# A change to a kernel

A Trainium2 kernel in raw Bass. Each change is traced through the code before it is run; then its result is given, and at the end why.

## The inputs

From the reference program:

~~~python
kernel_name = 'mk_xattn_ffn_d2_seqx_r4_5add20'
~~~

The reference program's inputs, by name, type and shape:

~~~text
x: float32 [4, 512, 256]
ctx_1024: float32 [4, 512, 256]
L0_xattn_W_diff: float32 [256, 256]
L0_xattn_b_diff: float32 [256]
L0_xattn_ln_g: float32 [256]
L0_xattn_ln_b: float32 [256]
L0_xattn_W1: float32 [1024, 256]
L0_xattn_b1: float32 [1024]
L0_xattn_W2: float32 [256, 1024]
L0_xattn_b2: float32 [256]
L0_ffn_W_in: float32 [256, 256]
L0_ffn_b_in: float32 [256]
L0_ffn_W_gate: float32 [256, 8]
L0_ffn_b_gate: float32 [8]
L0_ffn_W1: float32 [8, 256, 1024]
L0_ffn_b1: float32 [8, 1024]
L0_ffn_W2: float32 [8, 1024, 256]
L0_ffn_b2: float32 [8, 256]
L0_ffn_W_out: float32 [256, 256]
L0_ffn_b_out: float32 [256]
L1_xattn_Wq: float32 [256, 256]
L1_xattn_bq: float32 [256]
L1_xattn_Wk: float32 [256, 256]
L1_xattn_bk: float32 [256]
L1_xattn_Wv: float32 [256, 256]
L1_xattn_bv: float32 [256]
L1_xattn_Wo: float32 [256, 256]
L1_xattn_bo: float32 [256]
L1_ffn_w_red: float32 [256, 16]
L1_ffn_wg: float32 [8, 16]
L1_ffn_W1: float32 [8, 256, 512]
L1_ffn_b1: float32 [8, 512]
L1_ffn_W2: float32 [8, 512, 256]
L1_ffn_b2: float32 [8, 256]
~~~

## The kernel

This version passes the check below. Parts that the changes do not touch are left out, as marked.

~~~python
import numpy as np
import concourse.bass as bass
from concourse import mybir
from contextlib import ExitStack
from itertools import islice
F32 = mybir.dt.float32
F32R = mybir.dt.float32r
F16 = mybir.dt.float16
I32 = mybir.dt.int32
U32 = mybir.dt.uint32
ALU = mybir.AluOpType
ACT = mybir.ActivationFunctionType
AX = mybir.AxisListType
NB, TB, P, D = 4, 4, 128, 256
NT = NB * TB
S = 512
E = 8
TOK = 128
N0 = (2 * NT * P + E * (TOK - 1)) // TOK
N1 = (NT * P + E * (TOK - 1)) // TOK
H0, H1 = 1024, 512
NH, HD = 16, 16
WS = 64.0
K = 1024
# ... lines 25 to 31 left out
    def wait_ge(self, sem, value):
        if value > self.seen.get(sem.name, 0):
            self.eng.wait_ge(sem, value)
            self.seen[sem.name] = value
class Steps:
    def __init__(self, sem):
        self.sem, self.n, self.last = sem, {}, None
    def up(self, name):
        self.n[name] = self.n.get(name, 0) + 1
        self.last = (self.sem(name), self.n[name])
        return self.sem(name), 1
# ... lines 43 to 45 left out
        self.mm, self.ev, self.before = (full, use), (out, use), (out, use - 1)
# ... lines 47 to 60 left out
def weave(*gens):
    gens = [g for g in gens if g is not None]
    while gens:
        for g in list(gens):
            if next(g, gens) is gens:
# ... lines 66 to 84 left out
class Zone:
    def __init__(self, nc, start, length):
        self.nc, self.start, self.end, self.at = nc, start, start + length, start
    def __call__(self, name, *shape, dt=F32):
        t = self.nc.alloc_sbuf_tensor_at(name, list(shape), dt, offset=self.at)
        n = 2 if dt == F16 else 4
        for s in shape[1:]:
            n *= s
        self.at += n + (-n) % 32
        assert self.at <= self.end, (name, shape, self.at - self.end)
        return t
def build(nc, a, out):
    ctx = ExitStack()
    with ctx:
        sems = {}
        def sem(name):
            if name not in sems:
                sems[name] = ctx.enter_context(nc.semaphore("s_" + name))
            return sems[name]
        b0 = nc.sbuf_base + (-nc.sbuf_base) % 64
        PZ = Zone(nc, b0, 40 * K)
        WA = Zone(nc, PZ.end, 20 * K)
        SZ = Zone(nc, WA.end, 19 * K)
        MZ = Zone(nc, SZ.end, 128 * K)
        assert MZ.end <= nc.sbuf_usable_end
# ... lines 110 to 113 left out
        bgate = PZ("bgate", 128, E)
# ... lines 115 to 118 left out
        Wg = PZ("Wg", 128, 2, E)
# ... lines 120 to 123 left out
        pp, b1m = PZ("pp", 128, 16), PZ("b1m", 128, 64)
        U, ones = PZ("U", 128, 128), PZ("ones", 128, 128)
        io8, ioj = PZ("io8", 128, E), PZ("ioj", 128, 32)
# ... lines 127 to 131 left out
        tei0 = [PZ(f"tei0_{i}", 1, N0) for i in range(3)]
# ... lines 133 to 135 left out
        LNZ = Zone(nc, SZ.start + 16 * K, 3 * K)
# ... lines 137 to 141 left out
        tv, trash = TZ("tv", 128, 2, NT), TZ("trash", 128, N0)
        prow, qrow, qmask = TZ("prow", 128, 8), TZ("qrow", 128, 4), TZ("qmask", 128, 2, E)
        gi0, di0, gi1, di1 = (TZ(n, 128, k) for n, k in (("gi0", N0), ("di0", N0), ("gi1", N1), ("di1", N1)))
        TQ, TC, LQ, LC = (MZ(n, 128, 4, D) for n in ("TQ", "TC", "LQ", "LC"))
        DT = [MZ(f"DT{i}", 128, 2, S) for i in range(2)]
        LT = [MZ(f"LT{i}", 128, 2, S) for i in range(2)]
        ET = [MZ(f"ET{i}", 128, 4, S) for i in range(2)]
        CT = [MZ(f"CT{i}", 128, 4, D + 1) for i in range(2)]
        UB = [MZ(f"UB{i}", 128, D) for i in range(2)]
        UT = [MZ(f"UT{i}", 128, 2, 128) for i in range(2)]
        UZ = MZ("UZ", 128, 4, D)
        XB = MZ("XB", 128, 4, D)
        stage = [MZ.at + 4 * K, MZ.at + 8 * K, MZ.at + 12 * K]
        Q = [MZ(f"Q{i}", 128, 4, D) for i in range(3)]
        HT = [MZ(f"HT{i}", 128, 2, 2, S, dt=F16) for i in range(2)]
        gt_at = MZ.at
        G32 = [MZ(f"G32_{i}", 128, S) for i in range(2)]
        GT = [MZ(f"GT{i}", 128, 2, S, dt=F16) for i in range(8)]
        FZ = Zone(nc, MZ.at, MZ.end - MZ.at)
        gz = Zone(nc, gt_at, 40 * K)
        KVC = [gz(f"KVC{i}", 128, 2, S) for i in range(2)]
        KHL = [gz(f"KHL{i}", 128, 2, S, dt=F32R) for i in range(2)]
        VAB = gz("VAB", 128, 4, NH, 32)
        SR0 = [gz(f"SR0_{i}", 128, CH) for i in range(3)]
        SR = [FZ(f"SR{i}", 128, CH) for i in range(4)]
        SRS = [nc.alloc_sbuf_tensor_at(f"SRs{i}", [128, CH], F32, offset=o) for i, o in enumerate(stage)]
        lgz, top, idxu = FZ("lgz", 128, NT, E), FZ("top", 128, NT, 8), FZ("idxu", 128, NT, 8)
        lnm = [stats(FZ, f"m{i}", 4) for i in range(2)]
        XZ = Zone(nc, SZ.start, 16 * K)
        XN = XZ("XN", 128, 4, D)
        XTH = XZ("XTH", 128, 4, D)
        HL = XZ("HL", 128, 4, 2 * D, dt=F16)
        b2m0 = nc.alloc_sbuf_tensor_at("b2m0", [128, E * D], F32, offset=WA.start)
        SRW = [nc.alloc_sbuf_tensor_at(f"SRW{i}", [128, CH], F32, offset=WA.start + 4 * i * K) for i in range(3)]
        class Experts:
            def __init__(self, L, starts, hc, n, func, b1, b2, te, rings):
                self.L, self.hc, self.n, self.func, self.b1, self.b2, self.te = L, hc, n, func, b1, b2, te
# ... lines 179 to 187 stand in the diff
                self.ob = [rings(f"ob{L}_{i}", 128, D) for i in range(3)]
                self.m32 = [rings(f"m32_{L}_{i}", 128, 4, TOK) for i in range(2)]
                self.mh = [rings(f"mh{L}_{i}", 128, 4, TOK, dt=F16) for i in range(k)]
                self.ml = [rings(f"ml{L}_{i}", 128, 4, TOK, dt=F16) for i in range(k)]
                self.rows = nc.dram_tensor(f"rows{L}", (NT * P, 2 * D), F16, kind="Internal").ap()
                self.outs = nc.dram_tensor(f"outs{L}", (2 * NT * P + n * TOK, D), F32, kind="Internal").ap()
        class Split2:
            def __init__(self, *zones):
                self.zones = zones
            def __call__(self, name, *shape, dt=F32):
                n = 2 if dt == F16 else 4
                for s in shape[1:]:
# ... lines 200 to 206 stand in the diff
                self.L, self.ns, self.n, self.te, self.gi, self.di = L, ns, n, te, gi, di
                self.idxf = small(f"idxf{L}", 128, ns, 4)
                self.O, self.tmp = small(f"O{L}", 128, ns, 4, E), small(f"tmp{L}", 128, ns, 4, E)
                self.M, self.Mc, self.ms = small(f"M{L}", 128, 4, E, dt=F16), small(f"Mc{L}", 128, E, dt=F16), small(f"ms{L}", 128, E)
                self.rank, self.ri, self.kk, self.rl = (small(f"{x}{L}", 128, ns, 4) for x in ("rank", "ri", "kk", "rl"))
                self.rf, self.qf = small(f"rf{L}", 128, ns, 4), small(f"qf{L}", 128, ns, 4)
                self.cnt, self.tiles, self.be, self.b2 = (small(f"cnt{L}", 128, E), small(f"tiles{L}", 128, E), small(f"be{L}", 128, 2, E),
                                                          small(f"b2_{L}", 128, 2))
                self.sel, self.le, self.V = small(f"sel{L}", 128, n, dt=F16), small(f"le{L}", 128, n, dt=F16), small(f"V{L}", 128, 128, dt=F16)
                self.a1, self.a2, self.a3 = (small(f"a{i}_{L}", 128, n) for i in range(3))
                self.Q, self.R = big(f"Qh{L}", 128, ns * 4, 128, dt=F16), big(f"Rh{L}", 128, ns * 4, 128, dt=F16)
        R0 = Routing(0, 2, N0, FZ, XZ, tei0, gi0, di0)
        GB = [nc.alloc_sbuf_tensor_at(f"GB{b}", [128, 4, 2, D], F32, offset=MZ.start + (32 + 8 * b if b < 2 else 96 + 8 * b) * K) for b in range(NB)]
        cz = Split2(Zone(nc, WA.start, 18 * K), Zone(nc, SZ.start, 16 * K))
        MO = [cz(f"MO{i}", 128, 4, D) for i in range(2)]
        MT = [cz(f"MT{i}", 128, 2, S) for i in range(2)]
        AT = Zone(nc, MZ.start, 128 * K)
# ... lines 224 to 226 left out
        EZ = Split2(Zone(nc, WA.start, 18 * K), Zone(nc, SZ.start, 16 * K))
        EX = [EZ(f"EX{i}", 128, 2, S) for i in range(8)]
        LZ = Zone(nc, bin_off, K)
        ln3 = [stats(LZ, "a0", 4), stats(LZ, "a1", 12)]
        shift = [LZ("shift0", 128, 4), LZ("shift1", 128, 12)]
        MT_off, QHL_off, CX_off = WA.start + 18 * K, AT.at, AT.at + 4 * K
# ... lines 233 to 237 left out
        last_zone = AT.at
        MTR = nc.alloc_sbuf_tensor_at("MTR", [128, S], F32R, offset=MT_off)
        AZ = Zone(nc, SZ.start + 16 * K, 3 * K)
# ... lines 241 to 243 left out
        kd = nc.dram_tensor("kd", (NB, 2, 128, 2, S), F32, kind="Internal").ap()
        qd = nc.dram_tensor("qd", (NB, 2, 128, 2, S), F32, kind="Internal").ap()
        md = nc.dram_tensor("md", (NB, NH, S), F32, kind="Internal").ap()
        vd = nc.dram_tensor("vd", (NB, 128, 4, NH, 32), F32, kind="Internal").ap()
        BZ = Zone(nc, bc_off, 5 * K)
        b1m1, wgT, wgt = BZ("b1m1", 128, 32), BZ("wgT", 16, E), BZ("wgt", E, 64)
        lgz1, top1, idxu1 = BZ("lgz1", 128, NT, E), BZ("top1", 128, NT, 8), BZ("idxu1", 128, NT, 8)
        scr = BZ("scr", 128, NT)
        tei1 = [BZ(f"tei1_{i}", 1, N1) for i in range(3)]
        exz = BZ("exz", 128, NT, E)
        lng1 = [stats(BZ, f"g{i}", 4) for i in range(2)]
        HZ1 = Zone(nc, MZ.start + 16 * K, 16 * K)
        HL1 = HZ1("HL1", 128, 4, 2 * D, dt=F16)
        R1 = Routing(1, 1, N1, HZ1, HZ1, tei1, gi1, di1)
        VA_off = MZ.start + 80 * K
        SR1 = [nc.alloc_sbuf_tensor_at(f"SR1_{i}", [128, CH], F32, offset=VA_off + 4 * K * i) for i in range(2)]
        SR2 = [nc.alloc_sbuf_tensor_at(f"SR2_{i}", [128, CH], F32, offset=VA_off + 4 * K * i) for i in range(4)]
        XT1 = nc.alloc_sbuf_tensor_at("XT1", [128, 2, S], F32, offset=QHL_off)
# ... lines 262 to 268 stand in the diff
        bank_ap |= {"p0": PB[0][:, :], "p2": PB[1][:, :]}
        xv = a["x"].rearrange("b (t p) d -> b p t d", p=128)
        cv = a["ctx_1024"].rearrange("b (t p) d -> b p t d", p=128)
        ov = out.rearrange("b (t p) d -> p (b t) d", p=128)
        ring_of, uses = {}, {}
        for name, ids, total in (
                ("T", [0, 1], 14 * NB), ("S", [2, 3, 4], 14 * NB), ("Y", [5, 6, 7], 23 * NB + 3),
                ("eX0", [0, 1], N0), ("eU0", [2, 3, 4], 2 * N0), ("eD0", [5, 6, 7], N0), ("cT", [4, 5], 2 * NB), ("cY", [6, 7], 4 * NB),
                ("M", ["p0", "p2"], (32 + 2 + 4 + 3 + 6) * NB + 7 * (NB - 1) + 1), ("S2", [4, 5, 6], 64 * NB), ("o", [7], 4 * NB), ("R", [4, 5, 6, 7], 7 + 2),
                ("eX1", [0, 1], N1), ("eU1", [2, 3, 4], N1), ("eD1", [5, 6, 7], N1)):
            ring_of[name] = ids, [uses.get(BANK[i], 0) for i in ids], total
            for k, i in enumerate(ids):
                uses[BANK[i]] = uses.get(BANK[i], 0) + (total + len(ids) - 1 - k) // len(ids)
        def ring(name):
            return Ring(bank_ap, sem, *ring_of[name])
# ... lines 284 to 293 stand in the diff
                      m=(blocks(E0.w1h, E0.w1l, a["w1m0"]), SR + SRS, turn(8, 4) + [4, 5, 6, 0, 1, 2, 3, 4]),
                      p=(blocks(E0.w2h, E0.w2l, a["w2m0"]), SRW + SR[1:], [0, 1, 2, 3, 4, 5, 0, 1, 2, 4, 5, 0, 1, 2, 0, 1]),
                      n=(blocks(E1.w1h, E1.w1l, a["w1m1"]), SR1, turn(8, 2)), o=(blocks(E1.w2h, E1.w2l, a["w2m1"]), SR2, turn(8, 4)))
        chunk_dma, chunk_at, slot_of, loaded_chunks, split_chunks = {}, {}, {}, {}, 0
        for tag in "ampno":
            chunks, _, turns = splits[tag]
            chunk_at[tag] = split_chunks
            for i in range(len(chunks)):
                slot = slot_of[tag, i] = ("p" if tag == "p" else "w") + str(turns[i])
                loaded_chunks[slot] = loaded_chunks.get(slot, 0) + 16
                chunk_dma[tag, i] = (sem("d_" + slot), loaded_chunks[slot])
            split_chunks += len(chunks)
        def hi_token(tag, i):
            return sem("w_hi"), chunk_at[tag] + i + 1
        def lo_token(tag, i=-1):
            return sem("w_lo"), chunk_at[tag] + (i if i >= 0 else len(splits[tag][0]) - 1) + 1
        def tile_dma(what, L, j):
            k = 4 if what == "x" else 3
            return sem(f"d_e{what}{j % k}"), 16 * (j // k + 1 + (0, (N0 + k - 1 - j % k) // k)[L])
# ... lines 313 to 325 left out
        def order(p):
# ... lines 327 to 351 left out
            ex = p["experts"](E0)
# ... lines 353 to 391 left out
            ex = p["experts"](E1)
# ... lines 393 to 396 left out
        def sync_program(sync):
# ... lines 398 to 400 left out
            def load(name, o, i):
                n[name] = n.get(name, 0) + 16
                return sync.dma_start(o, i).then_inc(sem("d_" + name), 16)
# ... lines 404 to 421 left out
            def loads2():
# ... lines 423 to 430 left out
                load("wb", b1m[:, :], a["b1m0"])
# ... lines 432 to 434 left out
                load(f"c{b % 2}", CT[b % 2][:, :, 0:D], cv[b])
                yield from pause(16)
            def kv(b):
                yield from pause(6)
                if b + 2 < NB:
                    kv_load(b + 2)
            def split(tag):
                chunks, ring, turns = splits[tag]
                def fetch(i):
                    if tag == "m" and i == 8:
                        w.wait_ge(sem("h_lo"), NB)
                        w.wait_ge(sem("x1"), NB - 1)
                    if tag == "p" and i == 3:
                        w.wait_ge(*lo_token("m"))
                    if turns[i] in turns[:i]:
# ... lines 450 to 456 stand in the diff
                if tag == "p":
                    w.wait_ge(sem("x1"), NB)
                if tag == "n":
                    w.wait_ge(bO.banks[0][2], bO.base[0] + 4 * (NB - 1))
                if tag == "o":
                    w.wait_ge(bO.banks[0][2], bO.base[0] + 4 * NB)
                for i in range(ahead):
                    fetch(i)
                yield
                for i in range(len(chunks)):
                    yield
                    if i + ahead < len(chunks):
                        fetch(i + ahead)
                    yield
            def experts(M):
                yield
                if M.L == 0:
                    w.wait_ge(*lo_token("p"))
                    load("b2", b2m0[:, :], a["L0_ffn_b2"].rearrange("e d -> (e d)").partition_broadcast(128))
            def combine(b):
                all_out(w, E0)
                for s in range(2):
                    r0 = (s * NT + 4 * b) * P
                    load(f"g{b}", GB[b][:, :, s, :], E0.outs[r0:r0 + S].rearrange("(t p) d -> p t d", p=128))
# ... lines 481 to 491 left out
            def load_half(b, half):
# ... lines 493 to 498 left out
                sv = kd[b].rearrange("q (j r b) c n -> j q r (b c) n", j=2, r=16)
                for j in range(2):
                    for g, x in enumerate((0, 1, 0)):
                        r0 = 64 * j + 16 * g
                        load(f"ks{b % 2}{half}", KS[b % 2][r0:r0 + 16, sl, :].bitcast(F32), sv[j, x][:, sl])
# ... lines 504 to 517 left out
            def maxima(b, ahead=None):
                for half in range(2):
                    for t in range(4):
                        if ahead is not None and (half, t) == (1, 3):
# ... lines 522 to 533 left out
            def attend_loads():
                w.wait_ge(sem("xo"), NB)
                load("we", b1m1[:, :], a["b1m1"])
# ... lines 537 to 566 left out
            def attend_done():
                w.wait_ge(*lo_token("n"))
                w.wait_ge(bO.banks[0][2], bO.base[0] + 4 * NB)
                load("b2", b2m1[:, :], a["L1_ffn_b2"].rearrange("e d -> (e d)").partition_broadcast(128))
            def finish():
                all_out(w, E1)
                for b in range(NB):
                    load(f"g{b}", GB1[b][:, :, :], E1.outs[b * S:b * S + S].rearrange("(t p) d -> p t d", p=128))
# ... lines 575 to 583 left out
        def tensor_program(pe):
# ... lines 585 to 588 left out
            def transpose4(r, tiles):
                k = r.take()
                w.wait_ge(*k.before)
                for i, t in enumerate(tiles):
                    ins = pe.transpose(k.ap[0:t.shape[1], i * 128:(i + 1) * 128], t, ident[:, :])
# ... lines 594 to 649 left out
            def mlp(b):
                w.wait_ge(sem("h_hi"), b + 1)
                w.wait_ge(sem("h_lo"), b + 1)
                w.wait_ge(*lo_token("a", 1))
                for hc in range(8):
# ... lines 655 to 657 left out
                    for n, (wt, i, c) in enumerate(seq):
                        off = c * H0 + hc * 128
                        ins = pe.matmul(k.ap, wt[:, off:off + 128], HT[b % 2][:, i, c, :], start=n == 0, stop=n == 5)
                    ins.then_inc(k.full, 1)
                    yield
                w.wait_ge(*lo_token("a"))
                for t in range(4):
                    k = Y.take()
                    w.wait_ge(*k.before)
                    for hc in range(8):
                        w.wait_ge(sem("g_lo"), 8 * b + hc + 1)
                        for n, (i, x) in enumerate(((0, 0), (0, 1), (1, 0))):
                            ins = pe.matmul(k.ap[:, 0:D], GT[hc][:, i, t * 128:(t + 1) * 128], W2x[x][:, hc * D:(hc + 1) * D],
                                            start=hc == 0 and n == 0, stop=hc == 7 and n == 2)
# ... lines 672 to 674 left out
            def project(r, src, wi, c):
                k = r.take()
                w.wait_ge(*k.before)
                for kk in range(2):
                    ins = pe.matmul(k.ap[:, 0:S], Wqkv[:, wi, kk, c * 128:(c + 1) * 128], src[:, kk, :], start=kk == 0, stop=kk == 1)
# ... lines 680 to 693 left out
            def moe_pre(b):
# ... lines 695 to 717 left out
                for t in range(4):
                    for c in range(2):
                        ins = pe.matmul(k.ap[:, t * E:(t + 1) * E], xt[:, c, t * 128:(t + 1) * 128], Wg[:, c, :], start=c == 0, stop=c == 1)
# ... lines 721 to 734 left out
            def ranks(r, b, y):
# ... lines 736 to 739 left out
                for t in range(4):
                    c = slice(t * E, (t + 1) * E)
# ... lines 742 to 745 left out
                for t in range(4):
                    pe.matmul(k.ap[:, 4 * E:5 * E], oh[:, :], r.M[:, t, :], start=t == 0, stop=False)
                pe.matmul(k.ap[:, 4 * E:5 * E], oh[:, :], r.Mc[:, :], start=False, stop=True).then_inc(k.full, 1)
# ... lines 749 to 757 left out
            def route(r):
                if r is R1:
                    for x in (S2, o):
                        x.rest(w)
                y = Y if r is R0 else R
# ... lines 763 to 770 left out
            def experts(M):
                L, hc_n = M.L, M.hc
# ... lines 773 to 775 left out
                def load(j):
                    k = eX.take()
                    w.wait_ge(*k.before)
                    w.wait_ge(sem("idh"), 1)
                    w.wait_ge(*tile_dma("x", L, j))
                    kh = k.ap.bitcast(F16).rearrange("p (c n) -> p c n", c=8)
                    for c in range(4):
                        ins = pe.transpose(kh[:, c, :], M.xr[j % 4][:, c * 128:(c + 1) * 128], identh[:, :])
                    ins.then_inc(k.full, 1)
                    return k
                def up(j):
                    if j == 0:
                        w.wait_ge(*lo_token("mn"[L]))
                    w.wait_ge(*kx[j].ev)
                    for hc in range(hc_n):
                        if hc % 4 == 0:
                            k = eU.take()
                            w.wait_ge(*k.before)
                        hi, lo = M.w1h[hc::hc_n], M.w1l[hc::hc_n]
                        seq = [(hi[0], 0), (hi[1], 1), (hi[0], 2), (hi[1], 3), (lo[0], 0), (lo[1], 1)]
                        h4 = hc % 4
                        for i, (wt, xc) in enumerate(seq):
                            ins = pe.matmul(k.ap[:, h4 * TOK:(h4 + 1) * TOK], wt[:, bass.ds(regs[j], 128)], M.xt[j % 2][:, xc, :],
                                            start=i == 0, stop=i == 5)
                        if h4 == 3:
                            ins.then_inc(k.full, 1)
                        yield
                def down(j):
                    if j == 0:
                        w.wait_ge(*lo_token("po"[L]))
                    k = eD.take()
                    w.wait_ge(*k.before)
                    for hc in range(hc_n):
# ... lines 809 to 817 stand in the diff
                kx = {j: load(j) for j in range(2)}
                w.wait_ge(*te_at[L])
                regs = [pe.value_load(M.te[0][0:1, j:j + 1].bitcast(I32), min_val=0, max_val=(E - 1) * 128) for j in range(M.n)]
                yield
                lag = LAG[L]
                for j in range(M.n + lag):
                    ups = up(j) if j < M.n else nothing()
                    downs = down(j - lag) if j >= lag else nothing()
                    next(ups, None)
                    weave(ups, downs)
                    if j + 2 < M.n:
                        kx[j + 2] = load(j + 2)
                if L == 0:
                    for x in (eX, eU, eD):
                        x.rest(w)
            def combine(b):
# ... lines 834 to 941 left out
            def wg_norm():
# ... lines 943 to 945 left out
                pe.transpose(k.ap[0:16, 0:E], wgt[:, 32:48], ident[0:E, 0:E]).then_inc(k.full, 1)
            def gate(b):
# ... lines 948 to 963 left out
                for t in range(4):
                    ins = pe.matmul(k.ap[:, t * E:(t + 1) * E], XR1[:, t * 128:(t + 1) * 128], wgT[:, :], start=True, stop=True)
# ... lines 966 to 976 left out
        def scalar_program(act):
# ... lines 978 to 982 left out
            def read_out(r, dst, f=ACT.Copy, view=lambda x: x, **kw):
# ... lines 984 to 986 left out
            def pre(b):
# ... lines 988 to 1000 left out
                for src, dst, o in ((TQ, LQ, 0), (TC, LC, 4)):
                    for t in range(4):
                        ins = act.activation(dst[:, t, :], src[:, t, :], ACT.Ln, scale=rr8[i][:, 8 + o + t:9 + o + t],
# ... lines 1004 to 1012 left out
            def s_exp(b):
                for mc in range(4):
                    read_out(Sx, ET[b % 2][:, mc, :], ACT.Exp, scale=-1.0 / 16)
# ... lines 1016 to 1028 left out
            def mlp(b):
                if b == 0:
# ... lines 1031 to 1033 left out
                    w.wait_ge(*lo_token("a"))
                for hc in range(8):
                    w.wait_ge(sem("g_lo"), max(8 * b + hc - 1, 0))
                    read_out(Sx, G32[hc % 2][:, :], ACT.Gelu, bias=pp[:, 4 + hc:5 + hc], scale=1.0 / WS)
# ... lines 1038 to 1045 left out
                    k = Sx.take()
                    w.wait_ge(*k.mm)
                    w.wait_ge(sem(f"d_kw{c}"), 16 * b)
                    act.activation(KHL[c][:, 0, :], k.ap, ACT.Identity, bias=pp[:, 14 + c:15 + c]).then_inc(sem("k_hi"), 1)
                    yield
                for t in range(4):
                    Y.take()
                    yield
            def split(tag):
                chunks, bufs, turns = splits[tag]
                yield
                if tag == "p":
                    w.wait_ge(sem("x1"), NB)
                    w.wait_ge(*lo_token("m"))
                for i, (_, hi, _) in enumerate(chunks):
# ... lines 1061 to 1068 stand in the diff
                yield from pause(MP)
                xt = XTH[:, :, :].rearrange("p a n -> p (a n)").rearrange("p (c n) -> p c n", c=2)
                for c in range(2):
                    read_out(T, xt[:, c, :])
                yield from pause(2)
                for t in range(4):
                    kh = Y.take()
                    if t % 2:
                        yield
                w.wait_ge(*kh.ev)
                w.wait_ge(sem("d_hl0"), 16 * b)
                act.activation(HL[:, :, 0:D], XN[:, :, :], ACT.Copy).then_inc(sem("x_hi0"), 1)
                for c in range(2):
                    read_out(T, xt[:, c, :])
                yield from pause(2)
# ... lines 1084 to 1092 left out
            def route(r):
                te_at[r.L] = (Y if r is R0 else R).take().ev
                (Y if r is R0 else R).skip(1)
                if r is R0:
# ... lines 1097 to 1101 left out
            def experts(M):
                L, hc_n = M.L, M.hc
# ... lines 1104 to 1107 left out
                for j in range(M.n):
                    reg = act.value_load(M.te[1][0:1, j:j + 1].bitcast(I32), min_val=0, max_val=(E - 1) * hc_n)
                    for g in range(hc_n // 4):
                        x = j * (hc_n // 4) + g
# ... lines 1112 to 1114 left out
                        for h4 in range(4):
                            ins = act.activation(M.m32[x % 2][:, h4, :], k.ap[:, h4 * TOK:(h4 + 1) * TOK], M.func,
                                                 bias=M.b1[:, bass.ds(reg + 4 * g + h4, 1)], scale=1.0 / WS)
# ... lines 1118 to 1121 left out
            def combine(b):
                yield
                for t in range(4):
# ... lines 1125 to 1127 left out
                    act.activation(MO[b % 2][:, t, :], GB[b][:, t, 0, :], ACT.Copy, scale=ww[:, 0, tt:tt + 1]).then_inc(sem("mo_a"), 1)
# ... lines 1129 to 1134 left out
            def qprep(b):
# ... lines 1136 to 1139 left out
                for t in range(4):
                    ins = act.activation(XQ[:, t, :], X[:, 4 * b + t, :], ACT.Identity, scale=nt[:, at + t:at + t + 1], bias=sh[:, at + t:at + t + 1])
# ... lines 1142 to 1160 left out
            def attend(b, tails):
                for n in range(32):
# ... lines 1163 to 1165 left out
                    for i in range(2):
                        k = S2.take()
                        w.wait_ge(*k.mm)
                        act.activation(EX[m % len(EX)][:, i, :], k.ap, ACT.Exp, scale=0.25).then_inc(k.out, 1)
# ... lines 1170 to 1192 left out
            def gate(b):
# ... lines 1194 to 1202 left out
                act.activation(HL1[:, :, 0:D], XQ[:, :, :], ACT.Copy).then_inc(sem("x_hi1"), 1)
                yield
                w.wait_ge(*k.mm)
                act.activation(XR1[:, :], k.ap[0:16, 0:S], ACT.Copy).then_inc(k.out, 1)
# ... lines 1207 to 1217 left out
        def vector_program(v):
# ... lines 1219 to 1264 left out
            def pre(b):
# ... lines 1266 to 1268 left out
                for t in range(4):
                    ins = v.tensor_scalar(q[:, t, :], X[:, 4 * b + t, :], *sc[t], ALU.subtract, ALU.mult)
# ... lines 1271 to 1284 left out
                for src, o in ((TQ, 0), (TC, 4)):
                    for t in range(4):
                        ins = v.tensor_scalar(src[:, t, :], src[:, t, :], r[:, 8 + o + t:9 + o + t], r[:, 16 + o + t:17 + o + t], ALU.mult, ALU.add)
                ins.then_inc(*c.up("v"))
                w.wait_ge(*c.last)
                v.tensor_tensor(TQ[:, :, :], TQ[:, :, :], TC[:, :, :], ALU.subtract).then_inc(*c.up("dif"))
# ... lines 1291 to 1298 left out
            def rest(b):
# ... lines 1300 to 1319 left out
                for t in range(4):
                    ins = v.tensor_scalar(z[:, t, :], q[:, t, :], *sc[t], ALU.subtract, ALU.mult)
# ... lines 1322 to 1330 left out
                hi = HT[b % 2][:, 0, :, :].rearrange("p c (t n) -> p c t n", t=4)
                for cc in range(2):
                    ins = v.tensor_copy(hi[:, cc], zc[:, cc])
                ins.then_inc(*c.up("h_hi"))
                yield
            def mlp(b):
# ... lines 1337 to 1341 left out
                for hc in range(8):
                    k = Sx.take()
                    w.wait_ge(*k.ev)
                    v.tensor_copy(GT[hc][:, 0, :], G32[hc % 2][:, :]).then_inc(*c.up("g_hi"))
# ... lines 1346 to 1348 left out
                for t in range(4):
                    k = Y.take()
                    w.wait_ge(*k.mm)
                    v.scalar_tensor_tensor(out=q[:, t, :], in0=k.ap[:, 0:D], scalar=1.0 / WS, in1=q[:, t, :], op0=ALU.mult, op1=ALU.add).then_inc(k.out, 1)
# ... lines 1353 to 1355 left out
                for t in range(4):
                    ins = v.scalar_tensor_tensor(out=XB[:, t, :], in0=q[:, t, :], scalar=sc[t][0], in1=lng, op0=ALU.subtract, op1=ALU.mult)
# ... lines 1358 to 1364 left out
            def kv(b):
                for cc in range(2):
                    k = Sx.take()
                    w.wait_ge(sem("k_hi"), 2 * b + cc + 1)
                    w.wait_ge(sem(f"d_kw{cc}"), 16 * b)
                    v.scalar_tensor_tensor(out=KHL[cc][:, 1, :], in0=k.ap, scalar=pp[:, 14 + cc:15 + cc], in1=KHL[cc][:, 0, :].bitcast(F32),
                                           op0=ALU.add, op1=ALU.subtract).then_inc(k.out, 1)
                    yield
                for t in range(4):
                    k = Y.take()
                    w.wait_ge(*k.mm)
                    w.wait_ge(sem("d_vw"), 16 * b)
                    v.tensor_tensor(VAB[:, t, :, 0:16], k.ap[:, 0:D].rearrange("p (h d) -> p h d", d=16), bv.rearrange("p (h d) -> p h d", d=16),
                                    ALU.add).then_inc(k.out, 1)
                    yield
            def split(tag):
                chunks, bufs, turns = splits[tag]
                yield
                for i, (_, hi, lo) in enumerate(chunks):
                    yield
# ... lines 1385 to 1391 stand in the diff
                w.wait_ge(sem("x_lo0"), b)
                for t in range(4):
                    ins = v.tensor_scalar(XN[:, t, :], X[:, 4 * b + t, :], *sc[t], ALU.subtract, ALU.mult)
                ins.then_inc(*c.up("xn"))
                yield from pause(MP)
                T.skip(2)
                yield from pause(2)
                w.wait_ge(sem("d_wb"), 9 * 16)
                for t in range(4):
                    k = Y.take()
                    w.wait_ge(*k.mm)
                    v.tensor_tensor(XN[:, t, :], k.ap[:, 0:D], bin_[:, :], ALU.add).then_inc(k.out, 1)
                    if t % 2:
                        yield
                T.skip(2)
                yield from pause(2)
                k = Y.take()
                w.wait_ge(*k.mm)
                v.tensor_tensor(lgz[:, 4 * b:4 * b + 4, :], k.ap[:, 0:4 * E].rearrange("p (t e) -> p t e", e=E),
                                bgate[:, :].unsqueeze(1).to_broadcast([128, 4, E]), ALU.add).then_inc(k.out, 1)
# ... lines 1412 to 1427 left out
            def tables():
                k = Y.take()
                pi, sh, lo = (prow[:, i:i + 1] for i in range(3))
# ... lines 1431 to 1442 left out
                v.tensor_single_scalar(lo.bitcast(I32), pi.bitcast(I32), 15, ALU.bitwise_and)
                v.tensor_scalar(tv[:, 0, :], ioj[:, 0:NT], 128.0, p1, ALU.mult, ALU.add)
                v.tensor_scalar(trash[:, :], iotah[:, 0:N0], 128.0, pt, ALU.mult, ALU.add).then_inc(*c.up("v"))
# ... lines 1446 to 1448 left out
                v.tensor_copy(qk, lo.bitcast(I32)).then_inc(*c.up("v"))
# ... lines 1450 to 1453 left out
            def onehot(r, idx):
# ... lines 1455 to 1459 left out
                for s in range(ns):
                    ins = v.tensor_tensor(r.O[:, s], io8[:, :].unsqueeze(1).to_broadcast([128, 4, E]),
                                          r.idxf[:, s, :].unsqueeze(2).to_broadcast([128, 4, E]), ALU.is_equal)
# ... lines 1463 to 1468 left out
            def place(r, b, y):
                k, ns, last = y.take(), r.ns, b == NB - 1
                ranks = k.ap[:, 0:4 * E].rearrange("p (t e) -> p t e", e=E)
# ... lines 1472 to 1497 left out
                if last:
                    v.tensor_scalar(r.cnt[:, :].bitcast(I32), k.ap[:, 4 * E:5 * E], 127.0, None, ALU.add, ALU.bypass).then_inc(k.out, 1)
# ... lines 1500 to 1504 left out
                    v.tensor_tensor(r.be[:, :, :], qmask[:, :, :], r.cnt[:, :].unsqueeze(1).to_broadcast([128, 2, E]), ALU.mult).then_inc(*c.up("v"))
# ... lines 1506 to 1509 left out
                    v.tensor_scalar(r.sel[:, :], iotah[:, 0:r.n], r.b2[:, 0:1], qrow[:, 1:2], ALU.subtract, ALU.is_equal).then_inc(*c.up(f"sel{r.L}"))
# ... lines 1511 to 1523 left out
            def route(r):
# ... lines 1525 to 1534 left out
                v.tensor_scalar(r.gi[:, :].bitcast(U32), r.a1[:, :], 1.0, 0.0, ALU.subtract, ALU.max).then_inc(*c.up(f"gi{L}"))
                w.wait_ge(*k1.mm)
                hc = E0.hc if L == 0 else E1.hc
                for i, f in enumerate((128, hc, D)):
                    ins = v.tensor_scalar(r.te[i][:, :].bitcast(I32), k1.ap[0:1, 0:r.n], float(E - 1), float(f), ALU.min, ALU.mult)
# ... lines 1540 to 1547 left out
                if L == 0:
                    v.tensor_tensor(d01[:, :], top[:, :, 1], top[:, :, 0], ALU.subtract).then_inc(*c.up("d01"))
# ... lines 1550 to 1555 left out
                else:
                    v.tensor_tensor(exz[:, :, :], lgz1[:, :, :], top1[:, :, 0:1].to_broadcast([128, NT, E]), ALU.subtract).then_inc(*c.up("exz"))
# ... lines 1558 to 1561 left out
            def experts(M):
                L, hc_n = M.L, M.hc
                eX, eU, eD = ring(f"eX{L}"), ring(f"eU{L}"), ring(f"eD{L}")
                w.wait_ge(*c.last)
                def load(j):
                    k = eX.take()
                    w.wait_ge(*k.mm)
                    v.tensor_copy(M.xt[j % 2][:, :, :], k.ap.bitcast(F16)[:, 0:4 * TOK].rearrange("p (c n) -> p c n", c=4)).then_inc(k.out, 1)
                def up(j, gs):
                    for g in gs:
                        x = j * (hc_n // 4) + g
                        k = eU.take()
                        m, h, l = M.m32[x % 2], M.mh[x % len(M.mh)], M.ml[x % len(M.ml)]
                        w.wait_ge(*k.ev)
                        v.tensor_copy(h[:, :, :], m[:, :, :]).then_inc(*c.up("v"))
                        w.wait_ge(*c.last)
                        v.tensor_tensor(l[:, :, :], m[:, :, :], h[:, :, :], ALU.subtract).then_inc(*c.up(f"mid{L}"))
                def down(j):
                    if j == 0:
                        w.wait_ge(sem("d_b2"), 16 * (L + 1))
                    reg = v.value_load(M.te[2][0:1, j:j + 1].bitcast(I32), min_val=0, max_val=(E - 1) * D)
                    k = eD.take()
                    w.wait_ge(*k.mm)
# ... lines 1585 to 1590 stand in the diff
                yield
                w.wait_ge(*c.last)
                lag, gs = LAG[L], range(hc_n // 4)
                for j in range(M.n + lag):
                    if j < M.n:
                        up(j, gs[:-1])
                    if j + 2 < M.n:
                        load(j + 2)
                    if j >= lag:
                        down(j - lag)
                    if j < M.n:
                        up(j, gs[-1:])
            def combine_begin():
                all_out(w, E0)
                v.memset(MTR[64:65, :].bitcast(F32), 1.0).then_inc(*c.up("rows"))
            def combine(b):
# ... lines 1607 to 1631 left out
            def qprep(b):
# ... lines 1633 to 1636 left out
                for cc in range(2):
# ... lines 1638 to 1640 left out
                    v.scalar_tensor_tensor(out=QHL[cc][:, 1, :], in0=k.ap[:, 0:S], scalar=pp[:, 12 + cc:13 + cc], in1=QHL[cc][:, 0, :].bitcast(F32),
                                           op0=ALU.add, op1=ALU.subtract).then_inc(k.out, 1)
# ... lines 1643 to 1693 left out
            def wg_norm():
# ... lines 1695 to 1699 left out
                rsqrt(wgt[:, 16:17], 1, wgt[:, 20:24], parts=E)
# ... lines 1701 to 1710 left out
                v.tensor_copy(wgT[:, :], k.ap[0:16, 0:E]).then_inc(k.out, 1)
            def gate(b):
# ... lines 1713 to 1715 left out
                for t in range(4):
                    ins = v.tensor_scalar(XQ[:, t, :], X[:, 4 * b + t, :], *sc[t], ALU.subtract, ALU.mult)
# ... lines 1718 to 1728 left out
                v.tensor_copy(lgz1[:, 4 * b:4 * b + 4, :], k.ap[:, 0:4 * E].rearrange("p (t e) -> p t e", e=E)).then_inc(k.out, 1)
# ... lines 1730 to 1755 left out
        def pool_program(pool):
            w = Waits(pool)
            Sx, Y = ring("S"), ring("Y")
            def pre(b):
                yield from pause(9)
                w.wait_ge(sem("ln"), b + 1)
                pool.tensor_tensor(LQ[:, :, :], LQ[:, :, :], LC[:, :, :], ALU.subtract).then_inc(sem("lgr"), 1)
# ... lines 1763 to 1773 left out
            def rest(b):
# ... lines 1775 to 1786 left out
                hi, lo = (HT[b % 2][:, i, :, :].rearrange("p c (t n) -> p c t n", t=4) for i in range(2))
                for c in range(2):
                    ins = pool.tensor_tensor(lo[:, c], zc[:, c], hi[:, c], ALU.subtract)
                ins.then_inc(sem("h_lo"), 1)
                yield
            def mlp(b):
                for hc in range(8):
                    Sx.take()
                    w.wait_ge(sem("g_hi"), 8 * b + hc + 1)
                    pool.tensor_tensor(GT[hc][:, 1, :], G32[hc % 2][:, :], GT[hc][:, 0, :], ALU.subtract).then_inc(sem("g_lo"), 1)
# ... lines 1797 to 1813 left out
            def moe_pre(b):
# ... lines 1815 to 1819 left out
                pool.tensor_tensor(HL[:, :, D:2 * D], XN[:, :, :], HL[:, :, 0:D], ALU.subtract).then_inc(sem("x_lo0"), 1)
                w.wait_ge(sem("x_lo0"), b + 1)
                pool.dma_start(E0.rows[b * S:b * S + S].rearrange("(t p) d -> p t d", p=128), HL[:, :, :]).then_inc(sem("d_hl0"), 16)
# ... lines 1823 to 1830 left out
            def experts(M):
                L, r = M.L, (R0, R1)[M.L]
                eX, eD = ring(f"eX{L}"), ring(f"eD{L}")
                def fetch(j):
                    if j >= 4:
                        w.wait_ge(*eX.take().mm)
                    pool.indirect_dma_start(out=M.xr[j % 4][:, :], out_offset=None, in_=M.rows,
                                            in_offset=bass.IndirectOffsetOnAxis(ap=r.gi[:, j:j + 1].bitcast(U32), axis=0)
                                            ).then_inc(tile_dma("x", L, j)[0], 16)
                def store(j):
                    w.wait_ge(*eD.take().ev)
                    pool.indirect_dma_start(out=M.outs, out_offset=bass.IndirectOffsetOnAxis(ap=r.di[:, j:j + 1].bitcast(U32), axis=0),
                                            in_=M.ob[j % 3][:, :], in_offset=None).then_inc(tile_dma("o", L, j)[0], 16)
# ... lines 1844 to 1859 left out
            def qprep(b):
# ... lines 1861 to 1870 left out
                sv = qd[b].rearrange("q (j r b) c n -> j q r (b c) n", j=2, r=16)
                for j in range(2):
                    for g, x in enumerate((0, 0, 1)):
                        r0 = 64 * j + 16 * g
                        pool.dma_start(QS[b % 3][r0:r0 + 16, :, :].bitcast(F32), sv[j, x]).then_inc(sem(f"d_qs{b % 2}"), 16)
# ... lines 1876 to 1878 left out
            def gate(b):
                yield from pause(3 * GAP)
                w.wait_ge(sem("x_hi1"), b + 1)
                pool.tensor_tensor(HL1[:, :, D:2 * D], XQ[:, :, :], HL1[:, :, 0:D], ALU.subtract).then_inc(sem("x_lo1"), 1)
                w.wait_ge(sem("x_lo1"), b + 1)
                pool.dma_start(E1.rows[b * S:b * S + S].rearrange("(t p) d -> p t d", p=128), HL1[:, :, :]).then_inc(sem("d_hl1"), 16)
                yield from pause(4 * GAP + 2)
            order(dict(start=nop, kv_load=nop, loads1=nop, loads2=nop, pre=pre, s_exp=s_exp, rest=rest, mlp=mlp, kv=kv, split=skip_split,
                       moe_pre=moe_pre, tables=Y.take, route=lambda r: Y.skip(2) if r is R0 else None, experts=experts,
# ... lines 1888 to 1896 left out
def layouts(v):
    f = np.float32
    c = np.ascontiguousarray
    def kmaj(w, k):
        return c(w.reshape(k, 128, w.shape[-1]).transpose(1, 0, 2))
    def heads(w):
        return w.reshape(-1, 4, 2, 2, 16).transpose(0, 2, 3, 4, 1).reshape(w.shape)
# ... lines 1904 to 1934 left out
    d["b1m1"] = c(v["L1_ffn_b1"].reshape(32, 128).T)
    d["b1m0"] = c(v["L0_ffn_b1"].reshape(64, 128).T)
    return d
def kernel(**inputs):
# ... lines 1939 to 1942 left out
    aps = {n: nc.dram_tensor("in_" + n, x.shape, mybir.dt.from_np(x.dtype), kind="ExternalInput").ap()
# ... lines 1944 to 1948 left out
~~~

## The check

Each version is built for the chip and then run in the instruction-level simulator with its race detector on. The run must end, and the outputs must be finite and agree with the reference within bounds. A version can fail by a data race, a semaphore race, a deadlock, NaN or inf, wrong values, a read of memory that it has not written, or a refusal by the build. The simulator fills memory that was never written with NaN and refuses most reads of bytes that still belong to an earlier tile.

## Change 1, to the kernel above

~~~diff
--- before.py
+++ after.py
@@ -179,9 +179,11 @@
                 n1, n2 = E * 128, E * D
                 def blocks(name, n, os):
                     return [nc.alloc_sbuf_tensor_at(f"{name}{L}_{i}", [128, n], F16, offset=o) for i, o in enumerate(os)]
-                self.w1h, self.w1l, self.w2h, self.w2l = (
+                self.w1h, self.w1l, self.w2 = (
                     blocks(name, n, [o + 2 * n * i for o in os for i in range(k)])
-                    for name, n, os, k in zip(("w1h", "w1l", "w2h", "w2l"), (n1, n1, n2, n2), starts, (hc, hc, hc // 2, hc // 2)))
+                    for name, n, os, k in zip(("w1h", "w1l", "w2_"), (n1, n1, 2 * n2), starts, (hc, hc, hc // 2)))
+                w2 = [t[:, :].rearrange("p (e x n) -> p e x n", x=2, n=D) for t in self.w2]
+                self.w2h, self.w2l = ([t[:, :, i, :] for t in w2] for i in range(2))
                 k = hc // 4 * 2 + 1
                 self.xr = [rings(f"xr{L}_{i}", 128, 2 * D, dt=F16) for i in range(4)]
                 self.xt = [rings(f"xt{L}_{i}", 128, 4, TOK, dt=F16) for i in range(2)]
@@ -200,7 +202,7 @@
                     n *= s
                 z = next(z for z in self.zones if z.at + n + (-n) % 32 <= z.end)
                 return z(name, *shape, dt=dt)
-        E0 = Experts(0, [[MZ.start + (o + d) * K for d in (0, s)] for o, s in ((0, 32), (16, 32), (64, 16), (96, 16))], 8, N0, ACT.Relu, b1m, b2m0, tei0, Split2(
+        E0 = Experts(0, [[MZ.start + (o + d) * K for d in (0, s)] for o, s in ((0, 32), (16, 32), (64, 32))], 8, N0, ACT.Relu, b1m, b2m0, tei0, Split2(
             Zone(nc, WA.start + 12 * K, 8 * K), Zone(nc, SZ.start, 16 * K)))
         class Routing:
             def __init__(self, L, ns, n, small, big, te, gi, di):
@@ -262,7 +264,7 @@
         XR1 = nc.alloc_sbuf_tensor_at("XR1", [16, S], F32, offset=MT_off)
         EZ1 = Split2(Zone(nc, WA.start, 18 * K), Zone(nc, SZ.start, 16 * K))
         b2m1 = EZ1("b2m1", 128, E * D)
-        E1 = Experts(1, [[o, o + 8 * K] for o in (MZ.start + 32 * K, MZ.start + 48 * K, MZ.start + 64 * K, last_zone)], 4, N1, ACT.Gelu, b1m1, b2m1, tei1, EZ1)
+        E1 = Experts(1, [[o, o + 8 * K] for o in (MZ.start + 32 * K, MZ.start + 48 * K)] + [[MZ.start + 64 * K, last_zone]], 4, N1, ACT.Gelu, b1m1, b2m1, tei1, EZ1)
         GB1 = [nc.alloc_sbuf_tensor_at(f"GB1_{i}", [128, 4, D], F32, offset=MZ.start + 4 * i * K) for i in range(NB)]
         PB = [ctx.enter_context(nc.psum_tensor(f"pb{i}", [128, 1024], F32)) for i in range(4)]
         bank_ap = {i: PB[i // 2][:, i % 2 * 512:i % 2 * 512 + 512] for i in range(8)}
@@ -284,10 +286,15 @@
         def cut(hi, lo, src):
             return [(src[:, c:c + CH], hi[:, c:c + CH], lo[:, c:c + CH]) for c in range(0, hi.shape[1], CH)]
         def blocks(hi, lo, src):
-            n, k = hi[0].shape[1] // E, len(hi)
+            k = len(hi)
+            n = src.shape[1] // (E * k)
             m = CH // n
             sv = src.rearrange("p (e c n) -> p e c n", c=k, n=n)
-            return [(sv[:, e0:e0 + m, c, :], hi[c][:, e0 * n:(e0 + m) * n], lo[c][:, e0 * n:(e0 + m) * n]) for c in range(k) for e0 in range(0, E, m)]
+            if len(hi[0].shape) == 2:
+                hi, lo = ([t[:, :].rearrange("p (e n) -> p e n", n=n) for t in x] for x in (hi, lo))
+            return [(sv[:, e0:e0 + m, c, :], hi[c][:, e0:e0 + m, :], lo[c][:, e0:e0 + m, :]) for c in range(k) for e0 in range(0, E, m)]
+        def shaped(buf, like):
+            return buf if len(like.shape) == 2 else buf.rearrange("p (e n) -> p e n", e=like.shape[1])
         def turn(n, k):
             return [i % k for i in range(n)]
         splits = dict(a=(cut(*W1x, a["W1T"].rearrange("p c n -> p (c n)")) + cut(*W2x, a["W2T"].rearrange("p c n -> p (c n)")), SR0, turn(4, 3)),
@@ -450,7 +457,7 @@
                         w.wait_ge(*lo_token(tag, i - 1 - turns[i - 1::-1].index(turns[i])))
                     src = chunks[i][0]
                     buf = ring[turns[i]][:, :]
-                    load(slot_of[tag, i], buf if tag == "a" else buf.rearrange("p (e n) -> p e n", e=src.shape[1]), src)
+                    load(slot_of[tag, i], shaped(buf, src), src)
                 ahead = {"m": 4, "p": 6}.get(tag, len(ring))
                 if tag == "m":
                     w.wait_ge(sem("x1"), 1)
@@ -809,9 +816,8 @@
                         x = j * (hc_n // 4) + hc // 4
                         w.wait_ge(sem(f"mid{L}"), x + 1)
                         h, l = M.mh[x % len(M.mh)][:, hc % 4, :], M.ml[x % len(M.ml)][:, hc % 4, :]
-                        for src, wt in ((h, M.w2h[hc]), (l, M.w2h[hc]), (h, M.w2l[hc])):
-                            ins = pe.matmul(k.ap[:, 0:D], src, wt[:, bass.ds(regs[j] * 2, D)], start=hc == 0 and wt is M.w2h[0] and src is h,
-                                            stop=hc == hc_n - 1 and wt is M.w2l[hc])
+                        pe.matmul(k.ap, h, M.w2[hc][:, bass.ds(regs[j] * 4, 2 * D)], start=hc == 0, stop=False)
+                        ins = pe.matmul(k.ap[:, 0:D], l, M.w2[hc][:, bass.ds(regs[j] * 4, D)], start=False, stop=hc == hc_n - 1)
                         if hc == hc_n - 1:
                             ins.then_inc(k.full, 1)
                         yield
@@ -1061,8 +1067,10 @@
                     if tag == "m" and i == 8:
                         w.wait_ge(sem("z"), NB)
                         w.wait_ge(sem("h_lo"), NB)
+                    if tag == "p" and i in (12, 14):
+                        w.wait_ge(*lo_token("p", i // 2 + 3))
                     w.wait_ge(*chunk_dma[tag, i])
-                    act.activation(hi, bufs[turns[i]][:, :], ACT.Copy, scale=WS).then_inc(sem("w_hi"), 1)
+                    act.activation(hi, shaped(bufs[turns[i]][:, :], hi), ACT.Copy, scale=WS).then_inc(sem("w_hi"), 1)
                     yield
                     yield
             def moe_pre(b):
@@ -1385,7 +1393,7 @@
                     if tag == "p" and i >= 6:
                         w.wait_ge(*c.last)
                     w.wait_ge(*hi_token(tag, i))
-                    v.scalar_tensor_tensor(out=lo, in0=bufs[turns[i]][:, :], scalar=WS, in1=hi, op0=ALU.mult, op1=ALU.subtract).then_inc(*c.up("w_lo"))
+                    v.scalar_tensor_tensor(out=lo, in0=shaped(bufs[turns[i]][:, :], hi), scalar=WS, in1=hi, op0=ALU.mult, op1=ALU.subtract).then_inc(*c.up("w_lo"))
                     yield
             def moe_pre(b):
                 sc = ln_stats([X[:, 4 * b + t, :] for t in range(4)], lnm[b % 2], [(sem("x1"), b + 1)] * 4)
@@ -1585,6 +1593,9 @@
                     if j >= 3:
                         w.wait_ge(*tile_dma("o", L, j - 3))
                     v.scalar_tensor_tensor(out=M.ob[j % 3][:, :], in0=k.ap[:, 0:D], scalar=1.0 / WS, in1=M.b2[:, bass.ds(reg, D)],
+                                           op0=ALU.mult, op1=ALU.add).then_inc(*c.up("v"))
+                    w.wait_ge(*c.last)
+                    v.scalar_tensor_tensor(out=M.ob[j % 3][:, :], in0=k.ap[:, D:2 * D], scalar=1.0 / WS, in1=M.ob[j % 3][:, :],
                                            op0=ALU.mult, op1=ALU.add).then_inc(k.out, 1)
                 load(0)
                 load(1)
~~~

### Trace

Step 1. Hunks in order.
- `Experts`: `w2h`/`w2l` blocks (4 KiB each) become `w2` blocks `[128, 4096]` F16 (8 KiB), with hi and lo interleaved per expert; `w2h`/`w2l` become 3-D views.
- E0 and E1 start lists: four entries become three.
- `blocks`: `n` comes from the source; 3-D chunk views; new `shaped`.
- Sync `split`: load target through `shaped`.
- PE `down`: three matmuls per hc become two, one of them 512 wide, in the eD bank.
- Scalar `split`: new waits on `w_lo` at p 12 and 14; shaped input.
- Vector `split`: shaped `in0`.
- Vector `down`: two PSUM reads with a `v` increment and wait between them.

Step 2. E0 addresses, relative to MZ. `blocks(name, n, [o + 2 * n * i ...])` with n = 4096 steps 8192 B, k = 4, starts 64K and 96K. Blocks 0..7 sit at 64K + 8K·hc and end at 128K, the same total as the old 64..96 plus 96..128. The w1 lists give 0..16, 32..48 and 16..32, 48..64 as before. For E1, k = 2: blocks at 64K, 72K, `last_zone` and +8K, the same 16 KiB in each place. Three names, sizes, starts and ks zip evenly. Names `w2_0_i` and `w2_1_i` match no printed name.

Step 3. `blocks` shapes. The 4 KiB stage strides fit CH = 1024. For w2m0, `(e c n)` with E = 8, k = 8, D = 256 gives 16384 columns, so n = 256, m = 4 and 16 chunks, which matches the 16 turns. For w1m0, k = 16, n = 128, m = 8: 16 chunks as before. `hi[0].shape` has length 2 for w1 handles, which are rearranged; for w2 the views are `[128, 8, 256]`. `shaped` turns `[128,1024]` into 4×256 or 8×128, equal to `hi`, `lo` and `src`; tag a is 2-D and passes unchanged. The operands are legal SBUF patterns with partitions in dim 0.

Step 4. Where p chunks now land: chunk i fills hi and lo inside 64K+4K·i .. +4K. The old hi went to 64K+2K·i and only the vector engine wrote above 96K. Question: does scalar now overwrite staging? Adding MZ: 16K (TQ..LC), DT and LT to 32K, ET to 48K, CT 2×4128 B to 56K+64, UB, UT to 60K+64, UZ and XB to 68K+64, Q to 80K+64, HT to 88K+64, G32 and GT to 108K+64. SR[0..3] then start at 108K+64, 112K+64, 116K+64 and 120K+64. Ring p slots 3, 4, 5 are SR[1], SR[2], SR[3].

Step 5. Users of those slots by turns: slot 3 by chunk 3; slot 4 by 4 and 9; slot 5 by 5 and 10. Hi chunk 11 (108..112K) touches only SR[0], an m slot, and scalar waits `lo_token("m")` first. Hi 12 (112..116K) hits slot 3; hi 13 hits slot 3's last 64 B and slot 4; hi 14 hits slot 4's last 64 B and slot 5; hi 15 hits slot 5's last 64 B. The new wait at 12 is `lo_token("p", 9)`, which frees slots 3 and 4. At 14 it is `lo_token("p", 10)`, which frees slot 5. All four chunks are covered, and no load targets slots 3 to 5 after chunk 10.

Step 6. Can these waits hang? Lo 9 needs hi 9 and the DMA of chunk 9, all earlier than hi 12. Fetch 9 needs lo 4. In the weave, scalar handles chunk i at step 1+2i and vector at 2+2i, so lo 9 is at step 20 and hi 12 at step 25. No cycle appears.

Step 7. Region 124K+64 up holds `lgz`, `top`, `idxu` and the small R0 tiles. Formerly lo 14 (124..126K) on vector was the first overwrite; now hi 15 on scalar is. The vector route reads `top` for `d01`, so in passing code it stands before lo 14, vector step 30. Hi 15 is at scalar step 31, thus after route in the shared order as well. Scalar's R0 route body (lines 1097-1101) and `order` are left out, so its wait on `d01` is not visible. The printed DMA chain gives only lo 12 before hi 15 (slot 1 was last used by 12). No printed line shows a conflict; this remains a residual risk.

Step 8. Lower part, chunks 0..10 at 64..108K: XB, Q, HT, G32, GT, among others. Scalar waits `sem("x1")` for NB, after the last MLP results. The m staging at 72K+64..84K+64 is covered by `lo_token("m")`. Vector lo follows `hi_token` and inherits both. Lo 12 to 14 over slots 3 to 5 follow the vector engine's own reads, with the `c.last` wait kept for i >= 6.

Step 9. E1 tag o: chunks 0..3 at 64..80K, 4..7 at `last_zone`. Staging SR2 is 80..96K. Loads wait for bO at 4·NB, and scalar waits for `chunk_dma`. `last_zone = AT.at` lies after the printed AT users, and its 16 KiB were already written by this split. Nothing new is met in the printed lines.

Step 10. PE `down`. `regs[j]` = te·128; times 4 gives te·512, the expert's hi|lo pair; maximum 3584 + 512 = 4096, in bounds. The moving operand is 512 columns and the output is 512 fp32, exactly one bank; `k.ap` is 512 wide. Bank by hand: hc 0, h matmul with start clears the bits and writes 0..511; the l matmul adds on 0..255. hc 1: h adds on all, l on 0..255. Last hc: l has stop and increments `k.full`; PE matmuls complete in order, so the wide one is done. No matmul that writes columns 256..511 carries stop; the Trainium skill's PSUM page says that `last_mm` has no observable effect on hardware and that hardware allows a synchronised partial read. Products: l·hi and h·hi in 0..255, h·lo in 256..511, the same three terms as before. PE waits for `lo_token("po"[L])`, which implies both halves.

Step 11. Vector `down`. The first op gives psum[0:D]/WS + b2 in `ob`, with increment `v`; `w.wait_ge(*c.last)` covers the same-engine read-after-write; the second adds psum[D:2D]/WS in place and increments `k.out`. Each has one PSUM input. The bank's refill and the pool store's `eD.take().ev` both follow `k.out`, so neither comes after only the first op. The `tile_dma("o", L, j - 3)` wait precedes the first write. `v` counts are taken by `Steps`, so later waits shift with them.

Step 12. Weighing: layout, values, slot reuse and counts hold. The riskiest new access is scalar's hi write at 112..128K, closed for staging by `lo_token("p", i // 2 + 3)`; for routing tiles the residual risk of step 7 remains. The unstopped half of the bank is the second doubt. The forecast is a pass.

Verdict before the run: it passes the check (chance of passing: 82 in 100).

### Result

The version passed the check. It also gave the right result on a Trainium2 chip.

## Why change 1 passed

A near version failed with a data race:

~~~text
RaceCondition: Single-core race (core 0)
WRITE(w2_0_6_223) without proper synchronization with prior op READ(SR2_162) which is DVE instruction #854, but this WRITE is only synchronized with DVE instructions through #853.
[cut]
~~~

From that version to this one:

~~~diff
--- before.py
+++ after.py
@@ -1068,4 +1068,6 @@
                         w.wait_ge(sem("z"), NB)
                         w.wait_ge(sem("h_lo"), NB)
+                    if tag == "p" and i in (12, 14):
+                        w.wait_ge(*lo_token("p", i // 2 + 3))
                     w.wait_ge(*chunk_dma[tag, i])
                     act.activation(hi, shaped(bufs[turns[i]][:, :], hi), ACT.Copy, scale=WS).then_inc(sem("w_hi"), 1)
~~~

The change lets the scalar engine write `hi` into ground where this split once wrote only `lo`, from the vector engine. Chunk i of tag p now fills 4 KiB at 64K+4K·i above `MZ.start`. Chunk 13 is the second half of block 6, 116K to 120K. `SR[2]`, slot 4 of the p ring, starts at 116K+64, and the vector engine reads it for the low halves of chunks 4 and 9.

Without the added wait, `chunk_dma` orders hi 13 only through its load. That load reuses slot 2, so it waited for lo 8, not lo 9. The near version's message names exactly this pair of buffers: a write of `w2_0_6` against a DVE read of `SR2`. Likely these are hi 13 and lo 9, with #853 being lo 8; the message gives no chunk numbers.

`w.wait_ge(*lo_token("p", i // 2 + 3))` at i = 12 waits for lo 9, and hi 13 follows on the same queue. At i = 14 it names lo 10, which the load of chunk 14 (slot 0, after lo 11) already implies.

Before the change `hi` stopped at 96K, and of the w2 halves only `lo`, from the vector engine, went above that, with its `c.last` wait for `i >= 6`. The deciding rule, that an overwrite on another engine must wait for the reader, comes from the message and the code.

The trace in hindsight. Step 5 decided it: it laid the chunks over the slots and matched the wait at 12 to lo 9. It did not work out which order the loads already give; the message shows that the wait matters.

Step 5 is false in one place: "Hi chunk 11 (108..112K) touches only SR[0]". `GT` ends at 108K+64, so chunk 11 also covers the last 64 B of `GT[7]`; the `x1` wait in step 8 covers those. The zone `gz` also lays `VAB` over 104K+64 to 112K+64, which the map in step 4 leaves out; the lines that order its last readers are not all printed. Step 4's "only the vector engine wrote above 96K" holds for the w2 blocks alone: the pool engine writes parts of `GT` there, and loads fill `SR`.

Step 7 rested on left-out lines (the scalar `route` body and `order`); the pass settles its doubt for the simulated program. Step 10's doubt about columns 256 to 511 without `stop` is settled by the pass and by the right result on the chip.

To carry over. When a repacked layout makes a different engine the first to overwrite a staging slot, find the slot's last reader and check that the writer's wait reaches that exact chunk, since the wait behind the writer's own load may stop one chunk short.
